# A change to a kernel

A Trainium2 kernel in raw Bass. Each change is traced through the code before it is run; then its result is given, and at the end why.

## The inputs

From the reference program:

~~~python
kernel_name = 'mk_decoder_preln_d2_seqx_r8_87f63c'
~~~

The reference program's inputs, by name, type and shape:

~~~text
x: float32 [32, 128, 128]
ctx_1024: float32 [32, 77, 128]
mask_Bx1xS2_if1: int32 [32, 1, 77]
mask_Bx1xSxS2_ik0: int32 [32, 1, 128, 77]
L0_attn_gamma: float32 [128]
L0_attn_beta: float32 [128]
L0_attn_f_in_w: float32 [512, 128]
L0_attn_f_conv_w: float32 [256, 1, 4]
L0_attn_f_conv_b: float32 [256]
L0_attn_f_xproj_w: float32 [40, 256]
L0_attn_f_dt_w: float32 [256, 8]
L0_attn_f_dt_b: float32 [256]
L0_attn_f_A_log: float32 [256, 16]
L0_attn_f_D: float32 [256]
L0_attn_f_out_w: float32 [128, 256]
L0_attn_b_in_w: float32 [512, 128]
L0_attn_b_conv_w: float32 [256, 1, 4]
L0_attn_b_conv_b: float32 [256]
L0_attn_b_xproj_w: float32 [40, 256]
L0_attn_b_dt_w: float32 [256, 8]
L0_attn_b_dt_b: float32 [256]
L0_attn_b_A_log: float32 [256, 16]
L0_attn_b_D: float32 [256]
L0_attn_b_out_w: float32 [128, 256]
L0_xattn_Wq: float32 [128, 128]
L0_xattn_bq: float32 [128]
L0_xattn_Wkv: float32 [128, 256]
L0_xattn_bkv: float32 [256]
L0_xattn_Wout: float32 [128, 128]
L0_xattn_bout: float32 [128]
L0_ffn_gate_w: float32 [8, 128]
L0_ffn_beta: float32 [8]
L0_ffn_gate_proj_w: float32 [8, 128, 256]
L0_ffn_up_proj_w: float32 [8, 128, 256]
L0_ffn_down_proj_w: float32 [8, 256, 128]
L0_ffn_shared_gate_w: float32 [1, 128, 256]
L0_ffn_shared_up_w: float32 [1, 128, 256]
L0_ffn_shared_down_w: float32 [1, 256, 128]
L1_attn_wq: float32 [1024, 128]
L1_attn_wk: float32 [256, 128]
L1_attn_wv: float32 [256, 128]
L1_attn_wo: float32 [128, 1024]
L1_attn_q_norm_w: float32 [64]
L1_attn_k_norm_w: float32 [64]
L1_xattn_Wq: float32 [128, 128]
L1_xattn_bq: float32 [128]
L1_xattn_Wk: float32 [128, 128]
L1_xattn_bk: float32 [128]
L1_xattn_Wv: float32 [128, 128]
L1_xattn_bv: float32 [128]
L1_xattn_Wo: float32 [128, 128]
L1_xattn_bo: float32 [128]
L1_ffn_Wr: float32 [8, 128]
L1_ffn_W1: float32 [8, 128, 512]
L1_ffn_b1: float32 [8, 512]
L1_ffn_Wo: float32 [512, 128]
L1_ffn_bo: float32 [128]
L1_ffn_gamma: float32 [128]
L1_ffn_beta: float32 [128]
~~~

## The kernel

This version passes the check below. Parts that the changes do not touch are left out, as marked.

~~~python
from contextlib import ExitStack
import numpy as np
import concourse.bass as bass
from concourse import mybir
F32 = mybir.dt.float32
F32R = mybir.dt.float32r
BF16 = mybir.dt.bfloat16
I32 = mybir.dt.int32
ALU = mybir.AluOpType
ACT = mybir.ActivationFunctionType
AX = mybir.AxisListType
NB, T, D = 32, 128, 128
# ... lines 13 to 26 left out
E0, M0, K0 = 8, 256, 2
E1, M1 = 8, 512
MASKED = -1.0e30
def due(count):
    return not isinstance(count, int) or count > 0
class Alloc:
# ... lines 33 to 36 left out
    def clear(self):
        if self.sems:
            self.nc.clear_and_free_semaphores(self.sems)
            self.nc.all_engine_barrier()
    def sb(self, name, shape, dt=F32):
        return self.ctx.enter_context(self.nc.sbuf_tensor(self.prefix + name, shape, dt))
    def ps(self, name, shape, dt=F32):
        return self.ctx.enter_context(self.nc.psum_tensor(self.prefix + name, shape, dt))
    def sem(self, name):
        self.sems.append(self.nc.alloc_semaphore(self.prefix + name))
        return self.sems[-1]
def seqs(t, g):
    return t[:, bass.ts(g, GS)]
def bc(ap, axis, n):
    a = ap.unsqueeze(axis)
    shape = list(a.shape)
    shape[axis] = n
    return a.to_broadcast(shape)
class Shared:
    def __init__(self, nc, A):
        self.nc = nc
        self.x = A.sb("x", [128, NB, D])
        self.bn = A.sb("bn", [128, NB, 6])
        self.mean, self.var, self.rstd = (A.sb(n, [128, NB]) for n in ("mean", "var", "rstd"))
        self.t0, self.t1 = A.sb("t0", [128, NB]), A.sb("t1", [128, NB])
        self.minus_half = A.sb("minus_half", [128, 128])
        self.ident = A.sb("ident", [128, 128])
        self.ident_bf = A.sb("ident_bf", [128, 128], BF16)
    def next_stats(self, dve, g, sem):
        for i in range(GS):
            b = bass.ds(g * GS + i, 1)
            ins = self.nc.vector.bn_stats(self.bn[:, b, :], self.x[:, b, :])
        ins.then_inc(sem, 1)
LN_PARTS = (slice(0, GS), slice(GS, NB))
class Weights:
    def __init__(self, nc, ctx, prefix):
        self.alloc = Alloc(nc, ctx, prefix)
        self.loaded = self.alloc.sem("loaded")
        self.parts = []
    def tile(self, name, shape, src, dt=F32):
        t = self.alloc.sb(name, shape, dt)
        self.parts.append((t[tuple(slice(None) for _ in shape)], src))
        return t
    def part(self, dst, src):
        self.parts.append((dst, src))
    def load(self, sp):
        for dst, src in self.parts:
            sp.dma_start(dst, src).then_inc(self.loaded, 16)
    def all(self):
        return 16 * len(self.parts)
def walk_groups(eng, body):
    body(0, 0)
    body(1, 1)
    with eng.Fori(1, NG // 2) as j:
        body(2 * j, 0)
        body(2 * j + 1, 1)
def split_pass(mm, out, w_hi, w_lo, x_hi, x_lo, start, stop):
# ... lines 94 to 99 stand in the diff
        self.n = 2 * j + p
    def plus(self, k):
        return Seq(self.j + (self.p + k) // 2, (self.p + k) % 2)
    def real(self):
        return not isinstance(self.n, int) or 0 <= self.n < NB
    def quad(self, q):
        return NQ * self.n + q
def walk_sequences(eng, slot, ahead=2):
    turns = (ahead + 1) // 2
    def both(j):
        for p in range(2):
            for q in range(NQ):
                slot(Seq(j, p), q)
    for j in range(-turns, 1):
        both(j)
    with eng.Fori(1, NB // 2 - turns) as j:
        both(j)
    for j in range(NB // 2 - turns, NB // 2 + 1):
        both(j)
def mamba_weights(nc, ctx, w):
    W = Weights(nc, ctx, "mw_")
    NROW = FP_ROWS + DR + NS
    def both(name, shape):
        return W.alloc.sb(name, [128, 2] + shape)
    W.convw, W.win_u, W.win_z = both("convw", [TAPS, DI]), both("win_u", [DI]), both("win_z", [DI])
    W.convb, W.xproj, W.dtw = both("convb", [CH]), both("xproj", [CH, NROW]), both("dtw", [DI])
    W.dtb, W.alog, W.dskip = both("dtb", [CH]), both("alog", [CH, NS]), both("dskip", [CH])
    W.outw = both("outw", [CH, D])
    W.first, W.then = Weights(nc, ctx, "mw1_"), Weights(nc, ctx, "mw2_")
    for d, p in enumerate("fb"):
        soon = W if d else W.then
        urgent = W if d else W.first
        urgent.part(W.convw[:, d], w[p + "conv_w"].partition_broadcast(128))
        urgent.part(W.win_u[:, d], w[p + "in_wT"][:, 0:DI])
        if d == 0:
            W.gamma = W.first.tile("gamma", [128, 1], w["gamma"])
            W.beta = W.first.tile("beta", [128, 1], w["beta"])
        soon.part(W.convb[:, d], w[p + "conv_b"])
        soon.part(W.xproj[:, d], w[p + "xprojT"])
        soon.part(W.dtw[96:96 + DR, d], w[p + "dt_wT"])
        soon.part(W.dtb[:, d], w[p + "dt_b"])
        W.then.part(W.alog[:, d], w[p + "A_log"])
        if d == 0:
            W.sel32 = W.then.tile("sel32", [96, NS], w["sel32"])
        soon.part(W.win_z[:, d], w[p + "in_wT"][:, DI:2 * DI])
        W.part(W.dskip[:, d], w[p + "D"])
        W.part(W.outw[:, d], w[p + "out_wT"])
    return W
def mamba_layer(nc, S, W, masks, x_d, ident_d, ahead):
    NROW = FP_ROWS + DR + NS
    LAG, BUF = 3, 4
    with ExitStack() as ctx:
        A = Alloc(nc, ctx, "m_")
        wtap = A.sb("wtap", [128, 2, TAPS, DI])
        aexp = A.sb("aexp", [128, 2, CH, NS])
        aneg = A.sb("aneg", [128, 2, CH, NS])
        sel = A.sb("sel", [96, NS, 128], BF16)
# ... lines 157 to 181 left out
        py = A.ps("py", [128, CH, GT])
# ... lines 183 to 188 left out
        s = {n: A.sem(n) for n in names}
        x_in = [A.sem(f"x_in{g}") for g in range(NG)]
        crow_out = [A.sem(f"crow_out{d}") for d in range(2)]
        c_in = [A.sem(f"c_in{k}") for k in range(BUF)]
# ... lines 193 to 707 left out
def batch_masks(nc, ctx, some, w):
# ... lines 709 to 713 left out
    W.out_of_ready, W.least_ready = W.alloc.sem("out_of_ready"), W.alloc.sem("least_ready")
# ... lines 715 to 724 left out
def cross_attention_layer(nc, S, w, full_mask, W, ahead, some=None):
# ... lines 726 to 731 left out
    with ExitStack() as ctx:
        A = Alloc(nc, ctx, f"x{full_mask}_")
# ... lines 734 to 758 left out
        s = {n: A.sem(n) for n in """bqs_ready hm4_ready fill_ready
# ... lines 760 to 762 left out
        ctx_in = [A.sem(f"ctx_in{p}") for p in range(2)]
        mask_in = [A.sem(f"mask_in{p}") for p in range(2)]
        with nc.Block() as block:
# ... lines 766 to 785 left out
            def _(pe):
# ... lines 787 to 796 left out
                def scores(u):
# ... lines 798 to 805 left out
                    for e in range(Q2):
                        rows = slice(32 * (Q2 * u.h + e), 32 * (Q2 * u.h + e) + 32)
                        mm(ps[u.h][:, e, 0:QK], qT[u.p][rows, :], kd[u.p][rows, :, :], start=True, stop=False)
                    for e in range(Q2):
                        rows = slice(32 * (Q2 * u.h + e), 32 * (Q2 * u.h + e) + 32)
# ... lines 811 to 813 left out
                        else:
                            ins = mm(ps[u.h][:, e, 0:QK], fill[rows, :], bc(out_of[u.p][rows, :], 1, QH),
# ... lines 816 to 1014 left out
ROW = 400
XB, XR, ID = D, 2 * D, 3 * D
NT0 = K0 * NB * T // TILE + E0
ROW0 = D + 2 * E0
def moe_top2_weights(nc, ctx, w):
# ... lines 1020 to 1023 left out
    W.order = W.tile("order", [128, E0], w["order"].partition_broadcast(128))
    W.first = W.tile("first", [128, E0], w["first"].partition_broadcast(128))
    W.ramp = W.tile("ramp", [128, NM + 2 * NT0], w["ramp"].partition_broadcast(128))
    W.token = W.tile("token", [128, NB], w["token"])
    W.above = W.tile("above", [128, 128], w["above"])
    W.gud = W.tile("gud", [128, E0 + 1, 3 * M0], w["gud"])
    W.blank = w["blank"]
    W.sorted = nc.dram_tensor("c_sorted", [E0 * REGION + TILE, ROW0], F32).ap()
    W.routed = nc.dram_tensor("c_routed", [K0 * NB * T, D], F32).ap()
    return W
def moe_top2_layer(nc, S, W, ahead):
    MC = M0 // 128
    IN = TILE // 128
    NM = NB * T // TILE
    NT = NT0
    SHARED = E0
    BELOW = -1.0e38
    PARTS = (slice(0, GS), slice(GS, 4 * GS), slice(4 * GS, NB))
    KR, KO, KW = 4, 3, 3
    with ExitStack() as ctx:
        A = Alloc(nc, ctx, "c_")
        rows = A.sb("rows", [128, NB, ROW0])
        mv = A.sb("mv", [128, NB, 2])
        ve, rstd, nmr = (A.sb(n, [128, NB]) for n in ("ve", "rstd", "nmr"))
        gT = [A.sb(f"gT{p}", [128, GT]) for p in range(2)]
        logit, rival, best, best2, first, second, chosen, moved, based, mine = (
            A.sb(n, [128, GS, E0]) for n in
            ("logit", "rival", "best", "best2", "first", "second", "chosen", "moved", "based", "mine"))
        top, pick, place = (A.sb(n, [128, GS]) for n in ("top", "pick", "place"))
        keep, upto = (A.sb(n, [128, E0, GS]) for n in ("keep", "upto"))
        ones = A.sb("ones", [128, 128])
        run = [A.sb(f"run{k}", [128, E0]) for k in range(2)]
        count, tiles, end = (A.sb(n, [128, E0]) for n in ("count", "tiles", "end"))
        full = A.sb("full", [128, E0, NM])
        past, spent = (A.sb(n, [128, NT, E0]) for n in ("past", "spent"))
        which, skipped, from_, base = (A.sb(n, [128, NT]) for n in ("which", "skipped", "from", "base"))
        slot_of = A.sb("slot_of", [128, K0, NB], I32)
        expert, tile_at = (A.sb(n, [128, NT], I32) for n in ("expert", "tile_at"))
        tail_at = A.sb("tail_at", [128, E0], I32)
        sh_act = A.sb("sh_act", [128, GT])
        sh_h = A.sb("sh_h", [128, MC, GT])
        row = [A.sb(f"row{k}", [128, IN, ROW0]) for k in range(KR)]
        xT = [A.sb(f"xT{k}", [128, TILE]) for k in range(2)]
        wt = [A.sb(f"wt{k}", [128, 3 * M0]) for k in range(KW)]
        own = [A.sb(f"own{k}", [128, IN, 2]) for k in range(KW)]
        to = [A.sb(f"to{k}", [128, IN], I32) for k in range(KO)]
        act_of = [A.sb(f"act_of{k}", [128, MC, TILE]) for k in range(2)]
        h = [A.sb(f"h{k}", [128, MC, TILE]) for k in range(2)]
        done = [A.sb(f"done{k}", [128, IN, D]) for k in range(KO)]
        pt = [A.ps(f"pt{k}", [128, GT]) for k in range(2)]
        pg = [A.ps(f"pg{k}", [128, MC, TILE]) for k in range(2)]
        pu = [A.ps(f"pu{k}", [128, MC, TILE]) for k in range(2)]
        pd = [A.ps(f"pd{k}", [128, GS, D]) for k in range(2)]
        sh_pg, sh_pu, sh_pd = (p[:, :, :].rearrange("p a b -> p (a b)") for p in (pg[0], pu[0], pd[0]))
        pl = pg[1][:, 0, 0:GS * E0].rearrange("p (i e) -> p i e", e=E0)
        totals, ranks = (pu[1][:, k, 0:GS * E0] for k in range(2))
        r = {n: A.sem("sort_" + n) for n in """aggr ve_ready rstd nmr_ready xh_ready t_mm xT_ready l_mm const raw_ready
            sig_ready route chosen_ready dest_ready r_mm upto_ready rank run_ready place_ready table table_ready
            g_mm u_mm silu_ready h_ready d_mm x_ready""".split()}
        s = {n: A.sem(n) for n in """t_mm xT_ready w_ready own_ready to_ready g_mm u_mm silu_ready h_ready o_mm out_ready""".split()}
        blank_in, sorted_in = A.sem("blank_in"), A.sem("sorted_in")
        tile_in = [A.sem(f"tile_in{k}") for k in range(KR)]
        stored = [A.sem(f"stored{k}") for k in range(KO)]
        def real(j):
            return 0 <= j < NT
        with nc.Block() as block:
            @block.sync
            def _(sp):
                sp.dma_start(W.sorted[E0 * REGION:E0 * REGION + TILE], W.blank).then_inc(blank_in, 16)
                ahead.load(sp)
                sp.wait_ge(r["table_ready"], 1)
                for e in range(E0):
                    at = sp.value_load(tail_at[0:1, e:e + 1], min_val=e * REGION, max_val=e * REGION + NB * T)
                    sp.dma_start(W.sorted[bass.ds(at, TILE)], W.blank).then_inc(blank_in, 16)
                sp.wait_ge(r["table_ready"], 2)
                for j in range(NT):
                    at = sp.value_load(tile_at[0:1, j:j + 1], min_val=0, max_val=E0 * REGION)
                    if j == 0:
                        sp.wait_ge(blank_in, 16 * (E0 + 1))
                        sp.wait_ge(sorted_in, 16 * K0 * NB)
                    if due(j - KR + 1):
                        sp.wait_ge(s["t_mm"], j - KR + 1)
                        sp.wait_ge(s["own_ready"], j - KR + 1)
                    sp.dma_start(row[j % KR][:, :, :],
                                 W.sorted[bass.ds(at, TILE)].rearrange("(i t) c -> t i c", t=128)
                                 ).then_inc(tile_in[j % KR], 16)
                for k in range(KO):
                    sp.wait_ge(stored[k], 16 * IN * ((NT - 1 - k) // KO + 1))
            @block.tensor
            def _(pe):
                mm, tr = nc.tensor.matmul, nc.tensor.transpose
                pe.wait_ge(W.loaded, W.all())
                def group(g):
                    pe.wait_ge(r["xh_ready"], g + 1)
                    if due(g - 1):
                        pe.wait_ge(r["xT_ready"], g - 1)
                    for i in range(GS):
                        ins = tr(pt[g % 2][:, i * T:(i + 1) * T], rows[:, g * GS + i, 0:D], S.ident[:, :])
                    ins.then_inc(r["t_mm"], 1)
                def logits(g):
                    pe.wait_ge(r["xT_ready"], g + 1)
                    if due(g):
                        pe.wait_ge(r["raw_ready"], g)
                    for i in range(GS):
                        ins = mm(pl[:, i, :], gT[g % 2][:, i * T:(i + 1) * T], W.router[:, :], start=True, stop=True)
                    ins.then_inc(r["l_mm"], 1)
                def count_up(g):
                    pe.wait_ge(r["chosen_ready"], g + 1)
                    if due(g):
                        pe.wait_ge(r["run_ready"], g)
                        pe.wait_ge(r["rank"], 4 * g)
                    else:
                        pe.wait_ge(r["const"], 2)
                    mm(totals, ones[:, :], chosen[:, :, :].rearrange("p i e -> p e i"), start=True, stop=True)
                    mm(ranks, W.above[:, :], chosen[:, :, :].rearrange("p i e -> p (i e)"),
                       start=True, stop=True).then_inc(r["r_mm"], 1)
                def shared(g, c):
                    n = MC * g + c
                    cols = slice(c * 128, (c + 1) * 128)
                    pe.wait_ge(r["xT_ready"], g + 1)
                    if due(n):
                        pe.wait_ge(r["silu_ready"], n)
                        pe.wait_ge(r["h_ready"], n)
                    mm(sh_pg, W.gud[:, SHARED, cols], gT[g % 2][:, :], start=True, stop=True).then_inc(r["g_mm"], 1)
                    mm(sh_pu, W.gud[:, SHARED, M0 + c * 128:M0 + (c + 1) * 128], gT[g % 2][:, :],
                       start=True, stop=True).then_inc(r["u_mm"], 1)
                def shared_down(g):
                    pe.wait_ge(r["h_ready"], MC * (g + 1))
                    if due(g):
                        pe.wait_ge(r["x_ready"], g)
                    for i in range(GS):
                        for c in range(MC):
                            ins = mm(sh_pd[:, i * D:(i + 1) * D], sh_h[:, c, i * T:(i + 1) * T],
                                     W.gud[:, SHARED, 2 * M0 + c * D:2 * M0 + (c + 1) * D],
                                     start=c == 0, stop=c == MC - 1)
                    ins.then_inc(r["d_mm"], 1)
                group(0)
                logits(0)
                for g in range(NG):
                    shared(g, 0)
# ... lines 1164 to 1221 left out
            def _(act):
                A_ = nc.scalar.activation
                def norm(g):
# ... lines 1225 to 1227 left out
                    for b in range(g * GS, (g + 1) * GS):
                        ins = A_(rows[:, b, 0:D], S.x[:, b, :], ACT.Identity, bias=nmr[:, b:b + 1],
# ... lines 1230 to 1237 left out
                def weigh(g):
                    act.wait_ge(r["raw_ready"], g + 1)
                    into = rows[:, g * GS:(g + 1) * GS, D:ROW0].rearrange("p b (e w) -> p b e w", w=2)
# ... lines 1241 to 1287 left out
            def _(dve):
# ... lines 1289 to 1299 left out
                def choose(g):
# ... lines 1301 to 1339 left out
                    into = rows[:, g * GS:(g + 1) * GS, D:ROW0].rearrange("p b (e w) -> p b e w", w=2)
# ... lines 1341 to 1343 left out
                def rank(g):
# ... lines 1345 to 1359 left out
                    for k, mask in enumerate((first, second)):
                        dve.wait_ge(r["rank"], n + 2 + k)
                        if k:
                            dve.wait_ge(r["place_ready"], K0 * K0 * g + 2)
                        V.tensor_tensor(mine[:, :, :], based[:, :, :], mask[:, :, :], ALU.mult
                                        ).then_inc(r["place_ready"], 1)
                        dve.wait_ge(r["place_ready"], K0 * K0 * g + 2 * k + 1)
# ... lines 1367 to 1410 left out
                                    ).then_inc(r["table_ready"], 1)
                    V.tensor_scalar(expert[:, :], which[:, :], float(E0 - 1), None, ALU.min
                                    ).then_inc(r["table_ready"], 1)
                moments(0, PARTS[0])
                moments(1, PARTS[1])
                shift(0, PARTS[0])
                moments(2, PARTS[2])
                V.memset(ones[:, :], 1.0).then_inc(r["const"], 1)
                V.memset(keep[:, :, :], 1.0).then_inc(r["const"], 1)
                dve.wait_ge(r["const"], 2)
                V.memset(keep[:, :, 0:1], 0.0).then_inc(r["const"], 1)
                shift(1, PARTS[1])
                shift(2, PARTS[2])
                dve.wait_ge(W.loaded, W.all())
                V.tensor_copy(run[0][:, :], W.first[:, :]).then_inc(r["const"], 1)
                dve.wait_ge(r["const"], 4)
                for g in range(NG):
                    choose(g)
                    shared(g, 0)
                    rank(g)
                    if g + 1 == NG:
                        tables()
                    shared(g, 1)
                    shared_add(g)
                def gated(j):
                    dve.wait_ge(s["silu_ready"], j + 1)
                    dve.wait_ge(s["u_mm"], j + 1)
                    if due(j - 1):
                        dve.wait_ge(s["o_mm"], j - 1)
                    V.tensor_tensor(h[j % 2][:, :, :], act_of[j % 2][:, :, :], pu[j % 2][:, :, :], ALU.mult
                                    ).then_inc(s["h_ready"], 1)
                    dve.wait_ge(s["own_ready"], j + 1)
                    if due(j - KO + 1):
                        dve.wait_ge(stored[j % KO], 16 * IN * (j // KO))
                    V.tensor_copy(bc(to[j % KO][:, :], 2, 1), own[j % KW][:, :, 1:2]).then_inc(s["to_ready"], 1)
                def weighted(j):
                    dve.wait_ge(s["o_mm"], j + 1)
                    for i in range(IN):
                        ins = V.tensor_scalar(done[j % KO][:, i, :], pd[j % 2][:, i, :], own[j % KW][:, i, 0:1], None,
                                              ALU.mult)
                    ins.then_inc(s["out_ready"], 1)
                for j in range(NT + 1):
                    if real(j):
                        gated(j)
                    if real(j - 1):
                        weighted(j - 1)
            @block.gpsimd
            def _(pool):
                P = nc.gpsimd
                for n, cols in enumerate(PARTS):
                    pool.wait_ge(r["ve_ready"], n + 1)
                    P.tensor_tensor(rstd[:, cols], ve[:, cols], S.minus_half[:, cols], ALU.pow
                                    ).then_inc(r["rstd"], 1)
                for g in range(NG):
                    pool.wait_ge(r["xh_ready"], g + 1)
                    pool.wait_ge(r["sig_ready"], g + 1)
                    pool.wait_ge(r["dest_ready"], 2 * g + 2)
# ... lines 1468 to 1473 stand in the diff
                    pool.wait_ge(s["to_ready"], j + 1)
                    pool.wait_ge(s["out_ready"], j + 1)
                    for i in range(IN):
                        P.indirect_dma_start(
                            W.routed, bass.IndirectOffsetOnAxis(to[j % KO][:, i:i + 1], 0), done[j % KO][:, i, :], None,
                            bounds_check=K0 * NB * T - 1, oob_is_err=False).then_inc(stored[j % KO], 16)
def window_weights(nc, ctx, w):
    W = Weights(nc, ctx, "dw_")
    W.wq = W.tile("wq", [128, HL * HDL], w["wq"])
    W.wkv = W.tile("wkv", [128, 2 * KVL * HDL], w["wkv"])
    W.wo = W.tile("wo", [128, HL // 2, D], w["wo"])
    W.outside32 = W.tile("outside32", [128, T], w["outside"])
    W.qnw, W.knw = W.tile("qnw", [128, 1], w["qnw"]), W.tile("knw", [128, 1], w["knw"])
    return W
def window_attention_layer(nc, S, W, routed, ahead):
    NP = HL // 2
    NH = HL + KVL
    EPS = 1e-6
    with ExitStack() as ctx:
        A = Alloc(nc, ctx, "d_")
        outside = A.sb("outside", [128, T], BF16)
        kscale = A.sb("kscale", [128, 1])
        back = [A.sb(f"back{p}", [128, K0, D]) for p in range(2)]
        both = [A.sb(f"both{p}", [128, 1, D]) for p in range(2)]
        xbn = [A.sb(f"xbn{p}", [128, 6]) for p in range(2)]
        xmv = [A.sb(f"xmv{p}", [128, 2]) for p in range(2)]
        xve, xr = ([A.sb(f"{n}{p}", [128, 1]) for p in range(2)] for n in ("xve", "xr"))
        xh = A.sb("xh", [128, 1, D])
        xT = A.sb("xT", [128, T])
        sq = A.sb("sq", [128, NH, HDL])
        ssq, mean_sq, r = (A.sb(n, [128, NH]) for n in ("ssq", "mean_sq", "r"))
        qn = A.sb("qn", [128, HL, HDL])
        kn = A.sb("kn", [128, KVL, 2, HDL])
        v_early = [A.sb(f"v_early{p}", [128, KVL, HDL]) for p in range(2)]
        v = [A.sb(f"v{p}", [128, KVL, HDL]) for p in range(2)]
        qT = [A.sb(f"qT{p}", [128, NP, T]) for p in range(2)]
        kT = [A.sb(f"kT{p}", [128, KVL, 2, T]) for p in range(2)]
        top, den, rden = ([A.sb(f"{n}{q}", [128, QH]) for q in range(NQ)] for n in ("top", "den", "rden"))
        pr = [A.sb(f"pr{q}", [128, QH, T]) for q in range(NQ)]
        prT = [A.sb(f"prT{q}", [128, QH, T]) for q in range(2)]
        cT = [A.sb(f"cT{p}", [128, NP, T]) for p in range(2)]
        ps = [A.ps(f"ps{k}", [128, QH, T]) for k in range(2)]
        pt = A.ps("pt", [128, QH, T])
        py = A.ps("py", [128, 512])
        pq = [A.ps(f"pq{k}", [128, 512]) for k in range(2)]
        pkv = A.ps("pkv", [128, 512])
        px = A.ps("px", [128, 512])
        s = {n: A.sem(n) for n in """prep kscale both_ready in_ready xbn_ready xmv_ready xve_ready xr_ready xh_ready t_mm xT_ready qkv_mm sq_ready ssq_ready
            ms_ready r_ready qn_ready kn_ready ve_ready v_ready qkT_mm qT_ready kT_ready s_mm top_ready sub_ready
            exp_ready den_ready rden_ready norm_ready pt_mm prT_ready y_mm cT_ready o_mm x_ready stats kT_zero""".split()}
        routed_in = [A.sem(f"routed_in{p}") for p in range(2)]
        rows_of = routed.rearrange("(k r) d -> r k d", k=K0)
        with nc.Block() as block:
            @block.sync
            def _(sp):
                def load(b):
                    if due(b.n - 1):
                        sp.wait_ge(s["both_ready"], b.n - 1)
                    sp.dma_start(back[b.p][:, :, :], rows_of[bass.ds(b.n * T, T)]).then_inc(routed_in[b.p], 16)
# ... lines 1533 to 1818 left out
def moe_top1_weights(nc, ctx, w):
    NM = NB * T // TILE
    W = Weights(nc, ctx, "fw_")
    W.router = W.tile("router", [128, E1], w["router"])
    W.order = W.tile("order", [128, E1], w["order"].partition_broadcast(128))
    W.first = W.tile("first", [128, E1], w["first"].partition_broadcast(128))
    W.ramp = W.tile("ramp", [128, NM + 2 * NT], w["ramp"].partition_broadcast(128))
    W.above = W.tile("above", [128, 128], w["above"])
    W.b1 = W.tile("b1", [128, E1, M1 // 128], w["b1"])
    W.bo, W.gamma, W.beta = (W.tile(n, [128, D], w[n].partition_broadcast(128)) for n in ("bo", "gamma", "beta"))
    W.w1 = W.tile("w1", [128, E1, M1], w["w1"])
    W.wo = W.tile("wo", [128, M1 // 128, D], w["wo"])
    W.blank = w["blank"]
    W.sorted = nc.dram_tensor("f_sorted", [E1 * REGION + TILE, ROW], F32).ap()
    return W
def moe_top1_layer(nc, S, W, out_d):
    FC = M1 // 128
    IN = TILE // 128
    NM = NB * T // TILE
    OUT_EPS = 1e-12
    PARTS = (slice(0, GS), slice(GS, 4 * GS), slice(4 * GS, NB))
    KR, KO = 8, 3
    out_rows = out_d.rearrange("b t d -> (b t) d")
    with ExitStack() as ctx:
        A = Alloc(nc, ctx, "f_")
        rows = A.sb("rows", [128, NB, ROW])
        mv = A.sb("mv", [128, NB, 2])
        ve, rstd, nmr = (A.sb(n, [128, NB]) for n in ("ve", "rstd", "nmr"))
        gT = [A.sb(f"gT{p}", [128, GT]) for p in range(2)]
        best, chosen, moved, based, mine = (A.sb(n, [128, GS, E1]) for n in ("best", "chosen", "moved", "based", "mine"))
        top, pick, place = (A.sb(n, [128, GS]) for n in ("top", "pick", "place"))
        keep, upto = (A.sb(n, [128, E1, GS]) for n in ("keep", "upto"))
        ones = A.sb("ones", [128, 128])
        run = [A.sb(f"run{k}", [128, E1]) for k in range(2)]
        count, tiles, end = (A.sb(n, [128, E1]) for n in ("count", "tiles", "end"))
        full = A.sb("full", [128, E1, NM])
        past, spent = (A.sb(n, [128, NT, E1]) for n in ("past", "spent"))
        which, skipped, from_, base = (A.sb(n, [128, NT]) for n in ("which", "skipped", "from", "base"))
        slot_of = A.sb("slot_of", [128, NB], I32)
        expert, tile_at = (A.sb(n, [128, NT], I32) for n in ("expert", "tile_at"))
        tail_at = A.sb("tail_at", [128, E1], I32)
        row = [A.sb(f"row{k}", [128, IN, ROW]) for k in range(KR)]
        xT = [A.sb(f"xT{k}", [128, TILE]) for k in range(2)]
        w1 = [A.sb(f"w1_{k}", [128, M1]) for k in range(2)]
        gelu = [A.sb(f"gelu{k}", [128, FC, TILE]) for k in range(2)]
        y = [A.sb(f"y{k}", [128, IN, D]) for k in range(2)]
        part = [A.sb(f"part{k}", [128, IN, D]) for k in range(2)]
        done = [A.sb(f"done{k}", [128, IN, D]) for k in range(KO)]
        ybn = A.sb("ybn", [128, IN, 6])
        ymv = [A.sb(f"ymv{k}", [128, IN, 2]) for k in range(2)]
        yve, yr = ([A.sb(f"{n}{k}", [128, IN]) for k in range(2)] for n in ("yve", "yr"))
        pt = [A.ps(f"pt{k}", [128, GT]) for k in range(2)]
        pi = [A.ps(f"pi{k}", [128, FC, TILE]) for k in range(2)]
        py = [A.ps(f"py{k}", [128, GT]) for k in range(2)]
        pl = [py[p][:, 0:GS * E1].rearrange("p (i e) -> p i e", e=E1) for p in range(2)]
        totals, ranks = (pi[k][:, 0, 0:GS * E1] for k in range(2))
        r = {n: A.sem("sort_" + n) for n in """aggr ve_ready rstd nmr_ready xh_ready t_mm xT_ready l_mm const route chosen_ready
            r_mm upto_ready rank run_ready place_ready ids_ready row_ready table table_ready""".split()}
        s = {n: A.sem(n) for n in """t_mm xT_ready w_ready i_mm gelu_ready o_mm y_ready bn_ready mv_ready ve_ready
            r_ready part_ready out_ready""".split()}
        blank_in, sorted_in = A.sem("blank_in"), A.sem("sorted_in")
        tile_in = [A.sem(f"tile_in{k}") for k in range(KR)]
        stored = [A.sem(f"stored{k}") for k in range(KO)]
        def real(j):
            return 0 <= j < NT
        with nc.Block() as block:
            @block.sync
            def _(sp):
                sp.dma_start(W.sorted[E1 * REGION:E1 * REGION + TILE], W.blank).then_inc(blank_in, 16)
                sp.wait_ge(r["table_ready"], 1)
                for e in range(E1):
                    at = sp.value_load(tail_at[0:1, e:e + 1], min_val=e * REGION, max_val=e * REGION + NB * T)
                    sp.dma_start(W.sorted[bass.ds(at, TILE)], W.blank).then_inc(blank_in, 16)
                sp.wait_ge(r["table_ready"], 2)
                for j in range(NT):
                    at = sp.value_load(tile_at[0:1, j:j + 1], min_val=0, max_val=E1 * REGION)
                    if j == 0:
                        sp.wait_ge(blank_in, 16 * (E1 + 1))
                        sp.wait_ge(sorted_in, 16 * NB)
                    if due(j - KR + 1):
                        sp.wait_ge(s["out_ready"], j - KR + 1)
                        sp.wait_ge(stored[(j - KR) % KO], 16 * IN * ((j - KR) // KO + 1))
                    sp.dma_start(row[j % KR][:, :, :],
                                 W.sorted[bass.ds(at, TILE)].rearrange("(i t) c -> t i c", t=128)
                                 ).then_inc(tile_in[j % KR], 16)
            @block.tensor
            def _(pe):
                mm, tr = nc.tensor.matmul, nc.tensor.transpose
                pe.wait_ge(W.loaded, W.all())
                def group(g):
                    pe.wait_ge(r["xh_ready"], g + 1)
                    if due(g - 1):
                        pe.wait_ge(r["xT_ready"], g - 1)
                    for i in range(GS):
                        ins = tr(pt[g % 2][:, i * T:(i + 1) * T], rows[:, g * GS + i, 0:D], S.ident[:, :])
                    ins.then_inc(r["t_mm"], 1)
                def logits(g):
                    pe.wait_ge(r["xT_ready"], g + 1)
                    if due(g - 1):
                        pe.wait_ge(r["chosen_ready"], g - 1)
                    for i in range(GS):
                        ins = mm(pl[g % 2][:, i, :], gT[g % 2][:, i * T:(i + 1) * T], W.router[:, :],
                                 start=True, stop=True)
                    ins.then_inc(r["l_mm"], 1)
                def count_up(g):
                    pe.wait_ge(r["chosen_ready"], g + 1)
                    if due(g):
                        pe.wait_ge(r["run_ready"], g)
                    else:
                        pe.wait_ge(r["const"], 2)
                    mm(totals, ones[:, :], chosen[:, :, :].rearrange("p i e -> p e i"), start=True, stop=True)
                    mm(ranks, W.above[:, :], chosen[:, :, :].rearrange("p i e -> p (i e)"),
                       start=True, stop=True).then_inc(r["r_mm"], 1)
                group(0)
                logits(0)
                for g in range(NG):
                    if g + 1 < NG:
                        group(g + 1)
                        logits(g + 1)
                    count_up(g)
                def turn(j):
                    pe.wait_ge(tile_in[j % KR], 16 * (j // KR + 1))
                    pe.wait_ge(s["xT_ready"], j - 1) if due(j - 1) else pe.wait_ge(r["xT_ready"], NG)
                    for i in range(IN):
                        ins = tr(pt[j % 2][:, i * T:(i + 1) * T], row[j % KR][:, i, 0:D], S.ident[:, :])
                    ins.then_inc(s["t_mm"], 1)
                def project(j):
                    pe.wait_ge(s["xT_ready"], j + 1)
                    pe.wait_ge(s["w_ready"], j + 1)
                    if j == 0:
                        pe.wait_ge(r["run_ready"], NG)
                    for f in range(FC):
                        if f % 2 == 0 and due(FC * (j - 2) + f + 2):
                            pe.wait_ge(s["gelu_ready"], FC * (j - 2) + f + 2)
                        mm(pi[j % 2][:, f, :], w1[j % 2][:, f * 128:(f + 1) * 128], xT[j % 2][:, :],
                           start=True, stop=True).then_inc(s["i_mm"], 1)
                def back(j):
                    pe.wait_ge(s["gelu_ready"], FC * (j + 1))
                    if due(j - 1):
# ... lines 1958 to 1971 left out
            def _(act):
                A_ = nc.scalar.activation
                def norm(g):
# ... lines 1975 to 1977 left out
                    for b in range(g * GS, (g + 1) * GS):
                        ins = A_(rows[:, b, 0:D], S.x[:, b, :], ACT.Identity, bias=nmr[:, b:b + 1],
# ... lines 1980 to 2017 left out
            def _(dve):
# ... lines 2019 to 2029 left out
                def fill(g):
                    b = slice(g * GS, (g + 1) * GS)
                    V.tensor_tensor(rows[:, b, XR:XR + D], S.x[:, b, :], bc(W.beta[:, :], 1, GS), ALU.add)
                    dve.wait_ge(r["xh_ready"], g + 1)
                    V.tensor_tensor(rows[:, b, XB:XB + D], rows[:, b, 0:D], bc(W.bo[:, :], 1, GS), ALU.add
# ... lines 2035 to 2123 left out
                        fill(g + 1)
                    rank(g)
                tables()
                def add(j):
                    dve.wait_ge(s["o_mm"], j + 1)
                    if due(j - 1):
                        dve.wait_ge(s["part_ready"], j - 1)
                    V.tensor_tensor(y[j % 2][:, :, :], py[j % 2][:, 0:TILE].rearrange("p (i d) -> p i d", d=D),
                                    row[j % KR][:, :, XB:XB + D], ALU.add).then_inc(s["y_ready"], 1)
                    dve.wait_ge(s["y_ready"], j + 1)
                    if due(j):
                        dve.wait_ge(s["mv_ready"], j)
                    for i in range(IN):
                        ins = V.bn_stats(ybn[:, i, :], y[j % 2][:, i, :])
                    ins.then_inc(s["bn_ready"], 1)
                    dve.wait_ge(s["bn_ready"], j + 1)
                    if due(j - 1):
                        dve.wait_ge(s["part_ready"], j - 1)
                    for i in range(IN):
                        ins = V.bn_aggr(ymv[j % 2][:, i, :], ybn[:, i, :])
                    ins.then_inc(s["mv_ready"], 1)
                    dve.wait_ge(s["mv_ready"], j + 1)
                    if due(j - 1):
                        dve.wait_ge(s["r_ready"], j - 1)
                    V.tensor_scalar(yve[j % 2][:, :], ymv[j % 2][:, :, 1], OUT_EPS, None, ALU.add
                                    ).then_inc(s["ve_ready"], 1)
                    if due(j - 1):
                        dve.wait_ge(s["out_ready"], j - 1)
                    for i in range(IN):
                        ins = V.scalar_tensor_tensor(part[j % 2][:, i, :], y[j % 2][:, i, :], ymv[j % 2][:, i, 0:1],
                                                     W.gamma[:, :], ALU.subtract, ALU.mult)
                    ins.then_inc(s["part_ready"], 1)
                def finish(j):
                    dve.wait_ge(s["r_ready"], j + 1)
                    dve.wait_ge(s["part_ready"], j + 1)
                    if due(j - KO + 1):
                        dve.wait_ge(stored[j % KO], 16 * IN * (j // KO))
                    for i in range(IN):
                        ins = V.scalar_tensor_tensor(done[j % KO][:, i, :], part[j % 2][:, i, :], yr[j % 2][:, i:i + 1],
                                                     row[j % KR][:, i, XR:XR + D], ALU.mult, ALU.add)
                    ins.then_inc(s["out_ready"], 1)
                for j in range(2, NT + 3):
                    if real(j - 3):
                        finish(j - 3)
                    if real(j - 2):
                        add(j - 2)
            @block.gpsimd
            def _(pool):
                P = nc.gpsimd
                P.memset(rows[:, :, ID + 1:ROW], 0.0).then_inc(r["ids_ready"], 1)
                for n, cols in enumerate(PARTS):
                    pool.wait_ge(r["ve_ready"], n + 1)
                    P.tensor_tensor(rstd[:, cols], ve[:, cols], S.minus_half[:, cols], ALU.pow
                                    ).then_inc(r["rstd"], 1)
                P.iota(rows[:, :, ID:ID + 1].bitcast(I32), [[T, NB], [0, 1]], base=0, channel_multiplier=1
                       ).then_inc(r["ids_ready"], 1)
                pool.wait_ge(r["ids_ready"], 2)
                for g in range(NG):
# ... lines 2182 to 2187 stand in the diff
                    if real(j):
                        pool.wait_ge(s["ve_ready"], j + 1)
                        if due(j - 1):
                            pool.wait_ge(s["out_ready"], j - 1)
                        P.tensor_tensor(yr[j % 2][:, :], yve[j % 2][:, :], S.minus_half[:, 0:IN], ALU.pow
                                        ).then_inc(s["r_ready"], 1)
                    if real(j - 1):
                        q = j - 1
                        pool.wait_ge(s["out_ready"], q + 1)
                        for i in range(IN):
                            P.indirect_dma_start(
                                out_rows, bass.IndirectOffsetOnAxis(row[q % KR][:, i, ID:ID + 1].bitcast(I32), 0),
                                done[q % KO][:, i, :], None, bounds_check=NB * T - 1, oob_is_err=False
                            ).then_inc(stored[q % KO], 16)
                for k in range(KO):
                    pool.wait_ge(stored[k], 16 * IN * ((NT - 1 - k) // KO + 1))
def program(nc, a, out):
    with ExitStack() as ctx:
        S = Shared(nc, Alloc(nc, ctx, ""))
        def of(prefix):
            return {k[2:]: v for k, v in a.items() if k.startswith(prefix)}
        cross0 = cross_weights(nc, ctx, of("B_"), 0)
        with ExitStack() as first:
            mamba = mamba_weights(nc, first, of("A_"))
            masks = batch_masks(nc, first, cross0.some, of("B_"))
            mamba_layer(nc, S, mamba, masks, a["x"], a["ident"], cross0)
        moe2 = moe_top2_weights(nc, ctx, of("C_"))
        cross_attention_layer(nc, S, of("B_"), 0, cross0, moe2, cross0.some)
        window = window_weights(nc, ctx, of("D_"))
        moe_top2_layer(nc, S, moe2, window)
        cross1 = cross_weights(nc, ctx, of("E_"), 1)
        window_attention_layer(nc, S, window, moe2.routed, cross1)
        moe1 = moe_top1_weights(nc, ctx, of("F_"))
        cross_attention_layer(nc, S, of("E_"), 1, cross1, moe1)
        moe_top1_layer(nc, S, moe1, out)
def layout(inputs):
    f = {k: np.asarray(v) for k, v in inputs.items()}
    a = {"x": f["x"], "ident": np.eye(128, dtype=np.float32)}
    def col(v):
        return v.reshape(-1, 128).T
    a["A_sel32"] = np.tile(np.eye(2 * NS, dtype=np.float32)[:, :NS], (3, 1))
    a["A_gamma"], a["A_beta"] = col(f["L0_attn_gamma"]), col(f["L0_attn_beta"])
    for p in "fb":
        q, r = f"A_{p}", f"L0_attn_{p}_"
        a[q + "conv_w"] = f[r + "conv_w"][:, 0, :].T
        a[q + "in_wT"] = f[r + "in_w"].T
        a[q + "conv_b"] = col(f[r + "conv_b"])
        rows = f[r + "xproj_w"]
        spread = np.concatenate([rows[DR:], rows[DR:], rows[DR:], rows[:DR], rows[DR + NS:]]).T
        a[q + "xprojT"] = spread.reshape(CH, 128, -1).transpose(1, 0, 2)
        a[q + "dt_wT"] = f[r + "dt_w"].T
        a[q + "dt_b"] = col(f[r + "dt_b"])
        a[q + "A_log"] = f[r + "A_log"].reshape(CH, 128, NS).transpose(1, 0, 2)
        a[q + "D"] = col(f[r + "D"])
        a[q + "out_wT"] = f[r + "out_w"].T.reshape(CH, 128, D).transpose(1, 0, 2)
    wkv, bkv = f["L0_xattn_Wkv"], f["L0_xattn_bkv"]
    ctxT = f["ctx_1024"].transpose(2, 0, 1).reshape(D, NB * TC)
    head_of = np.repeat(np.eye(HX, dtype=np.float32), DKX, axis=0)
    mask = f["mask_Bx1xS2_if1"][:, 0, :]
    a.update({"B_wq": f["L0_xattn_Wq"], "B_wk": wkv[:, :D], "B_wv": wkv[:, D:], "B_wo": f["L0_xattn_Wout"],
# ... lines 2248 to 2256 left out
    blank[:, D + 1::2] = K0 * NB * T
# ... lines 2258 to 2298 left out
~~~

## The check

Each version is built for the chip and then run in the instruction-level simulator with its race detector on. The run must end, and the outputs must be finite and agree with the reference within bounds. A version can fail by a data race, a semaphore race, a deadlock, NaN or inf, wrong values, a read of memory that it has not written, or a refusal by the build. The simulator fills memory that was never written with NaN and refuses most reads of bytes that still belong to an earlier tile.

## Change 1, to the kernel above

~~~diff
--- before.py
+++ after.py
@@ -94,6 +94,9 @@
     mm(out, w_hi, x_hi, start=start, stop=False)
     mm(out, w_hi, x_lo, start=False, stop=False)
     return mm(out, w_lo, x_hi, start=False, stop=stop)
+def under_way(pool, landed, n, most=2):
+    if due(n - most):
+        pool.wait_ge(landed, 16 * (n - most))
 class Seq:
     def __init__(self, j, p):
         self.j, self.p = j, p
@@ -1468,6 +1471,7 @@
                     pool.wait_ge(r["place_ready"], K0 * K0 * (g + 1))
                     for b in range(g * GS, (g + 1) * GS):
                         for k in range(K0):
+                            under_way(pool, sorted_in, K0 * b + k)
                             P.indirect_dma_start(W.sorted, bass.IndirectOffsetOnAxis(slot_of[:, k, b:b + 1], 0),
                                                  rows[:, b, :], None).then_inc(sorted_in, 16)
                 for j in range(NT):
@@ -2182,6 +2186,7 @@
                     pool.wait_ge(r["row_ready"], g + 1)
                     pool.wait_ge(r["place_ready"], g + 1)
                     for b in range(g * GS, (g + 1) * GS):
+                        under_way(pool, sorted_in, b)
                         P.indirect_dma_start(W.sorted, bass.IndirectOffsetOnAxis(slot_of[:, b:b + 1], 0),
                                              rows[:, b, :], None).then_inc(sorted_in, 16)
                 for j in range(NT + 1):
~~~

### Trace

1. The hunks in order.
 - Hunk 1 adds module function `under_way(pool, landed, n, most=2)`. When `due(n - most)` holds, it makes the Pool queue wait for `landed` to reach `16 * (n - most)`. It touches no buffer or bank.
 - Hunk 2, in `moe_top2_layer`, calls it with `sorted_in` and `K0 * b + k` before each scatter of `rows[:, b, :]` into `W.sorted`.
 - Hunk 3, in `moe_top1_layer`, calls it with that layer's own `sorted_in` and `b` before each scatter.

2. Names and operands. `under_way` stands at module level after `due`, and both layers call it while tracing. `b`, `k` and `g` are Python integers from `range`, so `due(count)` evaluates `count > 0`. `pool` is the Block's engine argument, already used for `pool.wait_ge`. The thresholds are integers, and no operand, shape or allocation changes. Nothing here gives the build a reason to refuse.

3. Is the index the number of scatters already issued? In the top-2 layer `K0 = 2`, and the order is `b` ascending with `k` inside. So n runs 0, 1, 2, 3, ... up to 2 * 31 + 1 = 63. In the top-1 layer n = b runs 0 to 31. Both match the issue count, because each scatter does one `.then_inc(sorted_in, 16)`.

4. Can the new wait starve? For n = 0, 1, 2 the value n - 2 is not positive, so there is no wait. At n = 3 the wait is for 16, with scatters 0, 1 and 2 issued, supplying 48. At n = 32 the wait is for 480, with 512 issued. At n = 63 it is for 976, with 1008 issued. In the top-1 layer at b = 31 it is for 464, with 496 issued. Every threshold is below what earlier Pool DMAs will deliver, and those DMAs wait on nothing later. No cycle arises. The final `sp.wait_ge(sorted_in, 16 * K0 * NB)`, that is 1024, and `16 * NB`, that is 512, are still reached.

5. Which increments can satisfy the wait at n = 3? All three scatters go to one semaphore:
 `P.indirect_dma_start(W.sorted, ...).then_inc(sorted_in, 16)`.
 None was waited for before, since n = 1 and n = 2 skip the wait. The value 16 could therefore come from scatter 0, scatter 1 or scatter 2, or from a mixture of their per-engine +1 writes. The Trainium skill's DMA page says that each participating SDMA engine posts its own +1, and that two DMAs in flight on one semaphore let a later one's early completions fill the count. It asks for one semaphore per in-flight slot.

6. Does issue on one Pool queue close that? The same page says nothing orders DMAs across the 16 engines, and that placing them on one queue is no substitute for the completion semaphore. The waits between them only set a lower bound on the sum. At n = 4 the threshold is 32 while scatters 0 to 3 have been issued, for 64. At n = 32 the threshold is 480 against 512 issued. The slack is always 32, so no partial wait identifies which DMAs landed. The ambiguity remains from n = 3 to n = 63.

7. Do the other waits in the code have the same form? `tile_in` is one semaphore per row slot, and its waits are per slot. `gated` waits for `stored[j % KO]` at `16 * IN * (j // KO)`, which is the full sum issued to that slot so far; the next store on the slot follows `out_ready` for the later tile. `blank_in` is awaited at `16 * (E0 + 1)`, the total, and `sorted_in` itself was awaited by the SP queue only at its total. At a full total only one outcome is possible. The new waits ask for partial sums with further increments outstanding, so they differ in kind.

8. Does the ambiguity damage data? `rows` and `slot_of` are only read by the scatters, and their producers are awaited through `place_ready` (and `row_ready` and `ids_ready` in top-1). No buffer is reused on the strength of the new waits; they merely throttle. The reads of `W.sorted` still follow the total. So values, finiteness and memory ordering stay as before. The fault lies in the semaphore use alone.

9. Hunk 3 by the same trace: at b = 3 the wait is for 16 with scatters 0, 1 and 2 in flight on one `sorted_in`. It has the same fault, but the top-2 layer runs earlier in `program`, so hunk 2 meets it first.

10. Weighing. Build, deadlock, data race and wrong values are all closed above. The partial wait on `sorted_in` at n = 3 in `moe_top2_layer` can be met by different unordered increments on any schedule where three scatters are outstanding, and nothing printed orders them. The forecast is that the race detector reports a semaphore race there. The remaining chance of passing is that the detector regards equal increments from one queue as ordered.

Verdict before the run: it fails with a semaphore race (chance of passing: 12 in 100).

### Result

The version failed with a semaphore race.

~~~text
SemaphoreRace: Pool (I-13117) waits for semaphore $142 c_sorted_in >= 16, which can be met by Pool (I-13108) (incremented it to 16) and also by Pool (I-13114) (incremented it to 48): on hardware the wait may pass after either.
~~~

## Trying a fix

Step 5 found this: Pool I-13117 is its n = 3 wait for c_sorted_in >= 16; I-13108 is scatter 0 and I-13114, reaching 48, scatter 2. Step 9 names the top-1 twin. Both need one semaphore per scatter in flight, awaited at its full sum.

~~~diff
--- before.py
+++ after.py
@@ -95,7 +95,9 @@
     mm(out, w_hi, x_lo, start=False, stop=False)
     return mm(out, w_lo, x_hi, start=False, stop=stop)
-def under_way(pool, landed, n, most=2):
-    if due(n - most):
-        pool.wait_ge(landed, 16 * (n - most))
+def under_way(pool, landed, n):
+    most = len(landed)
+    if due(n // most):
+        pool.wait_ge(landed[n % most], 16 * (n // most))
+    return landed[n % most]
 class Seq:
     def __init__(self, j, p):
@@ -1085,5 +1087,5 @@
             g_mm u_mm silu_ready h_ready d_mm x_ready""".split()}
         s = {n: A.sem(n) for n in """t_mm xT_ready w_ready own_ready to_ready g_mm u_mm silu_ready h_ready o_mm out_ready""".split()}
-        blank_in, sorted_in = A.sem("blank_in"), A.sem("sorted_in")
+        blank_in, sorted_in = A.sem("blank_in"), [A.sem(f"sorted_in{k}") for k in range(2)]
         tile_in = [A.sem(f"tile_in{k}") for k in range(KR)]
         stored = [A.sem(f"stored{k}") for k in range(KO)]
@@ -1104,5 +1106,6 @@
                     if j == 0:
                         sp.wait_ge(blank_in, 16 * (E0 + 1))
-                        sp.wait_ge(sorted_in, 16 * K0 * NB)
+                        for landed in sorted_in:
+                            sp.wait_ge(landed, 16 * K0 * NB // len(sorted_in))
                     if due(j - KR + 1):
                         sp.wait_ge(s["t_mm"], j - KR + 1)
@@ -1472,7 +1475,7 @@
                     for b in range(g * GS, (g + 1) * GS):
                         for k in range(K0):
-                            under_way(pool, sorted_in, K0 * b + k)
+                            landed = under_way(pool, sorted_in, K0 * b + k)
                             P.indirect_dma_start(W.sorted, bass.IndirectOffsetOnAxis(slot_of[:, k, b:b + 1], 0),
-                                                 rows[:, b, :], None).then_inc(sorted_in, 16)
+                                                 rows[:, b, :], None).then_inc(landed, 16)
                 for j in range(NT):
                     pool.wait_ge(s["to_ready"], j + 1)
@@ -1881,5 +1884,5 @@
         s = {n: A.sem(n) for n in """t_mm xT_ready w_ready i_mm gelu_ready o_mm y_ready bn_ready mv_ready ve_ready
             r_ready part_ready out_ready""".split()}
-        blank_in, sorted_in = A.sem("blank_in"), A.sem("sorted_in")
+        blank_in, sorted_in = A.sem("blank_in"), [A.sem(f"sorted_in{k}") for k in range(2)]
         tile_in = [A.sem(f"tile_in{k}") for k in range(KR)]
         stored = [A.sem(f"stored{k}") for k in range(KO)]
@@ -1899,5 +1902,6 @@
                     if j == 0:
                         sp.wait_ge(blank_in, 16 * (E1 + 1))
-                        sp.wait_ge(sorted_in, 16 * NB)
+                        for landed in sorted_in:
+                            sp.wait_ge(landed, 16 * NB // len(sorted_in))
                     if due(j - KR + 1):
                         sp.wait_ge(s["out_ready"], j - KR + 1)
@@ -2187,7 +2191,7 @@
                     pool.wait_ge(r["place_ready"], g + 1)
                     for b in range(g * GS, (g + 1) * GS):
-                        under_way(pool, sorted_in, b)
+                        landed = under_way(pool, sorted_in, b)
                         P.indirect_dma_start(W.sorted, bass.IndirectOffsetOnAxis(slot_of[:, b:b + 1], 0),
-                                             rows[:, b, :], None).then_inc(sorted_in, 16)
+                                             rows[:, b, :], None).then_inc(landed, 16)
                 for j in range(NT + 1):
                     if real(j):
~~~

Scatter n waits for `16 * (n // 2)` on semaphore n % 2, which is all that was issued there, and the next increment follows that wait. At most two scatters stay under way. SP then waits for 512 on each semaphore in top-2 and 256 in top-1, again full totals. Each layer needs one more semaphore, and a left-out use of `sorted_in` would break; both risks look small. Chance of passing: 93 in 100.

The patched version passed the check.

The run confirms that the detector accepts full-sum waits on two semaphores per layer; the patched version was not run on a chip. The patch cures the fault and keeps the throttle in both layers. It gives up one scatter of overlap: the failing version let a third be issued with two still in flight, the patched one allows two. The top-1 twin never failed alone, so its hunk is not proven separately.

## Why change 1 failed

A wait for at least a count is safe when each increment that it did not count is ordered after the wait or after the increments that it counted. The detector's message applies this rule, and the Trainium skill's DMA page warns of the hazard when two DMAs in flight share one semaphore. Before the change, SP waited for the full total alone, so nothing was left uncounted. The ambiguity exists on a chip, but the printed code shows no harm to the data there, since the new wait only throttles. What can break is the throttle: the count of 16 at n = 3 may be a mixture of +1 writes from three unfinished scatters.

The trace in hindsight. Steps 5 and 6 decided it and hold: the partial threshold leaves increments outstanding that nothing orders. The result settles step 10's doubt: the checker does not treat these equal increments from one queue as ordered. Step 8 names too few waits: in `moe_top2_layer` Pool also waits for `xh_ready`, `sig_ready` and `dest_ready` before the scatters. Its conclusion is unaffected. Step 9's second fault, in `moe_top1_layer`, was not reported by any run. The patched version does not have it: there n = b, and `landed[n % most]` is awaited at `16 * (n // most)`, all that was issued on it.

To carry over. When a change waits for a count on a semaphore that several DMAs share, look at every increment that the threshold does not count. If one is ordered neither after the wait nor after the counted increments, the wait races. One semaphore per in-flight slot, awaited at all that was issued on it, is one way to end that.
